# A change to a kernel

A Trainium2 kernel in Tile for eight cores. Each change is traced through the code before it is run; then its result is given, and at the end why.

## The inputs

From the reference program:

~~~python
kernel_name = 'mk_prb_d1_jaxref_r8_4fb7e9'
~~~

The reference program's inputs, by name, type and shape, before any split over the cores:

~~~text
L0_attn_x: bfloat16 [1, 2048, 128]
L0_attn_w_qkv: bfloat16 [3072, 128]
L0_attn_w_fproj: bfloat16 [64, 32]
L0_attn_b_fproj: bfloat16 [64]
L0_attn_w_out: bfloat16 [128, 1024]
L0_attn_b_out: bfloat16 [128]
L0_ffn_w_router: bfloat16 [8, 128]
L0_ffn_w_gate: bfloat16 [256, 128]
L0_ffn_w_down: bfloat16 [8, 128, 256]
~~~

## The kernel

This version passes the check below. Parts that the changes do not touch are left out, as marked.

~~~python
import numpy as np
import ml_dtypes
from concourse import mybir
import concourse.bass as bass
from concourse.libnrt import PhysicalAddress
from concourse.replica_groups import get_dma_mask_from_physical, logical_to_physical_core_id
F = mybir.ActivationFunctionType
A = mybir.AluOpType
AX = mybir.AxisListType
BF = mybir.dt.bfloat16
F32 = mybir.dt.float32
N = 2048
D = 128
NT = 16
HD = 64
NE = 8
CAP = 320
EPS = 1e-5
SAFE = 1e25
def input_shard_spec():
    return {}
def _tables():
    bf = ml_dtypes.bfloat16
    pos = (np.arange(128)[None, :] * NT + np.arange(NT)[:, None]).reshape(-1).astype(np.float32)
    freqs = (10000.0 ** (-np.arange(0, HD, 2, dtype=np.float32) / HD)).astype(np.float32)
    ang = (pos[None, :] * freqs[:, None]).astype(np.float64)
    cos = np.repeat(np.cos(ang), 2, axis=0)
    sin = np.repeat(np.sin(ang), 2, axis=0)
    cs = np.stack([np.tile(cos, (2, 1)), np.tile(sin, (2, 1))], axis=1)
    ff = np.arange(1, 17, dtype=np.float64)
    fa = pos[None, :].astype(np.float64) * ff[:, None]
    four = np.concatenate([np.sin(fa), np.cos(fa), np.ones((1, N))], axis=0)
    ident = np.eye(128)
    tri = np.triu(np.ones((128, 128)), 1)
    return cs.astype(bf), four.astype(bf), np.concatenate([ident, tri], axis=1).astype(bf)
def _peers(arm):
    first = arm.logical - arm.logical % 8
    phys = [logical_to_physical_core_id(first + r, arm.node_id_4) for r in range(8)]
    return arm.logical % 8, arm.pa.phys, phys
def kernel(tc, ins, outs):
# ... lines 41 to 55 left out
    PE, ACT = mybir.EngineType.PE, mybir.EngineType.Activation
    DVE, POOL = mybir.EngineType.DVE, mybir.EngineType.Pool
    with (
        tc.sbuf_pool(name="const", bufs=1) as cp,
        tc.sbuf_pool(name="work", bufs=2) as wk,
        tc.psum_pool(name="ps", bufs=2) as ps,
    ):
        nc.scalar.preload_act_table_set("natural_log_exp_and_others")
        S = [ps.tile([128, 2, 512], F32, tag=f"s{k}", bufs=1, name=f"s{k}") for k in range(3)]
        O = ps.tile([128, 512], F32, tag="o", bufs=1, name="o")
        X = ps.tile([128, 512], F32, tag="x", bufs=1, name="x")
        bank = [X[:]]
        def slot(dt=F32):
            return bank[0] if dt == F32 else bank[0].bitcast(dt)
        xt = cp.tile([128, 9, D], BF, name="xt")
        xb = cp.tile([128, 2, D], BF, name="xb")
        xv = x[0, :, :].rearrange("(p i) d -> p i d", i=NT)
        cm = cp.tile([128, 256], BF, name="cm")
        ident = cm[:, 0:128]
        tri = cm[:, 128:256]
        wqk = cp.tile([128, 3, D], BF, name="wqk")
        cs = cp.tile([128, 2, N], BF, name="cs")
        four = cp.tile([33, N], BF, name="four")
        wfs = cp.tile([64, 32], BF, name="wfs")
        wft = cp.tile([33, 128], BF, name="wft")
        wos = cp.tile([128, 8, D], BF, name="wos")
        wgs = cp.tile([128, 2, D], BF, name="wgs")
        wrs = cp.tile([8, D], BF, name="wrs")
        wds = cp.tile([128, NE, 256], BF, name="wds")
        bo = cp.tile([128, D], BF, name="bo")
        def ldx(c):
            nc.sync.dma_start(out=xt[:, 4 * c : 4 * c + 4, :], in_=xv[:, 4 * c : 4 * c + 4, :])
        def ldcs(c, q=nc.sync):
            q.dma_start(out=cs[:, :, 512 * c : 512 * c + 512], in_=cs_d[:, :, 512 * c : 512 * c + 512])
# ... lines 90 to 116 left out
        epsb = cp.tile([128, 1], F32, name="epsb")
        vaug = cp.tile([128, NT, 2, 65], BF, name="vaug")
        wT = cp.tile([128, 5, 128], BF, name="wT")
        st = cp.tile([128, 9, 6], F32, name="st")
        mv = cp.tile([128, 9, 2], F32, name="mv")
        rstd = cp.tile([128, 9], F32, name="rstd")
        recall = cp.tile([128, NT, 2], F32, name="recall")
        xn = cp.tile([128, 9, D], BF, name="xn")
        xnT = cp.tile([128, N], BF, name="xnT")
        fenc = cp.tile([128, N], BF, name="fenc")
        qT = cp.tile([128, N], BF, name="qT")
        kT = cp.tile([128, N], BF, name="kT")
        recvA = cp.tile([128, 8, 256], BF, name="recvA")
        recvB = cp.tile([128, 8, 544], BF, name="recvB")
        flags = recvB[:, 0, 512:544].rearrange("p (i h) -> p i h", h=2)
        resall = cp.tile([128, 8, 2, D], BF, name="resall")
        res = cp.tile([128, 2, D], BF, name="res")
        base = cp.tile([128, 2, D], F32, name="base")
        woT = cp.tile([128, 8, D], BF, name="woT")
        lgE = cp.tile([128, NT, NE], F32, name="lgE")
        comb = cp.tile([128, NT, NE], F32, name="comb")
        wrT = cp.tile([128, NE], BF, name="wrT")
        wgT = cp.tile([128, 256], BF, name="wgT")
        wdT = cp.tile([128, 2, NE, D], BF, name="wdT")
        ones = cp.tile([128, 1], BF, name="ones")
# ... lines 142 to 144 left out
        warm = cp.tile([128, 512], BF, name="warm")
# ... lines 146 to 150 left out
        def stats(c):
            for i in range(4 * c, 4 * c + 4):
                nc.vector.bn_stats(st[:, i, :], xt[:, i, :])
            for i in range(4 * c, 4 * c + 4):
                nc.vector.bn_aggr(mv[:, i, :], st[:, i, :])
        def head_weights(tw):
            nc.scalar.copy(wT[:, 0:3, :], tw[:, 0:384].rearrange("p (j d) -> p j d", j=3))
            src = tw[:, 0:256].rearrange("p (g i two) -> p g i two", g=4, two=2)
            dst = wT[:, 3:5, :].rearrange("p j (h two i) -> p (j h) two i", h=2, two=2)
            nc.scalar.mul(dst[:, :, 0, :], src[:, :, :, 1], -1.0)
            nc.scalar.copy(dst[:, :, 1, :], src[:, :, :, 0])
        def rs(i0, i1):
            sl = slice(i0, i1)
            lv = wk.tile([128, i1 - i0], F32, name=f"lv{i1 - i0}")
            nc.scalar.activation(lv[:], mv[:, sl, 1], F.Ln, bias=epsb[:])
            nc.scalar.activation(rstd[:, sl], lv[:], F.Exp, scale=-0.5)
        def norm(i, eng):
            eng.tensor_scalar(
                xn[:, i, :], xt[:, i, :], mv[:, i, 0:1], rstd[:, i : i + 1], op0=A.subtract, op1=A.mult
            )
        def xtr_mm(dst, c):
            for j in range(4):
                nc.tensor.transpose(dst[:, 128 * j : 128 * j + 128], xn[:, 4 * c + j, :], ident)
        def fe_mm(dst, c):
            nc.tensor.matmul(dst, wft[:], four[:, 512 * c : 512 * c + 512], start=True, stop=True)
        def proj(ps_ap, j, sl):
            nc.tensor.matmul(ps_ap, wT[:, j, :], xnT[:, sl], start=True, stop=True)
        def rope_u(c, j, dst):
            sl = slice(256 * c, 256 * c + 256)
            pa = slot()
            proj(pa[:, 0:256], j, sl)
            proj(pa[:, 256:512], 3 + j, sl)
            t1 = wk.tile([128, 2, 256], BF, name="t1")
            nc.vector.tensor_tensor(
                out=t1[:], in0=pa.rearrange("p (a c) -> p a c", a=2), in1=cs[:, :, sl], op=A.mult
            )
            t3 = wk.tile([128, 256], BF, name="t3")
            nc.vector.tensor_tensor(out=t3[:], in0=t1[:, 0, :], in1=fenc[:, sl], op=A.add)
            nc.vector.tensor_tensor(out=dst[:, sl], in0=t3[:], in1=t1[:, 1, :], op=A.add)
        def v_mm(dst, c):
            for j in range(4):
                i = 4 * c + j
                nc.tensor.matmul(
                    dst[:, 128 * j : 128 * j + 128], xnT[:, 128 * i : 128 * i + 128], wT[:, 2, :], start=True, stop=True
                )
        v_done = set()
        def v_out(src, c, copy):
            v_done.add(c)
            copy(vaug[:, 4 * c : 4 * c + 4, :, 0:64], src.rearrange("p (i h d) -> p i h d", i=4, h=2))
        def vproj(c):
            pv = slot()
            v_mm(pv, c)
            v_out(pv, c, nc.vector.tensor_copy)
        def exact():
            with tc.sbuf_pool(name="exact", bufs=1) as ep:
                xa = ep.tile([128, NT, D], BF, name="xa")
                acc = ep.tile([128, NT, D], F32, name="acc")
                w3 = ep.tile([128, 3, D], BF, name="w3")
                qt = ep.tile([128, 128], BF, name="qt")
                wor = ep.tile([128, 128], BF, name="wor")
                fo = ep.tile([128, NT, D], BF, name="fo")
                pe = ep.tile([128, 2, 1024], BF, name="pe")
                pT = ep.tile([128, NT, 128], BF, name="pT")
                on = ep.tile([128, 2, 64], BF, name="on")
                oT = ep.tile([128, 128], BF, name="oTx")
                sm = ep.tile([128, 8], F32, name="sm")
                ht = ep.tile([128, 2, 128], BF, name="ht")
                eg = ep.tile([128, 2, 128], F32, name="eg")
                ye = ep.tile([128, NE, D], F32, name="yx")
                nc.sync.dma_start(out=xa[:], in_=xv)
                with tc.For_i(0, NT, 1) as i:
# ... lines 222 to 229 left out
                    nc.scalar.activation(eg[:], ph, F.Exp, scale=-1.0)
                    nc.vector.tensor_scalar(eg[:], eg[:], 1.0, None, op0=A.add)
                    nc.vector.reciprocal(eg[:], eg[:])
                    nc.vector.tensor_tensor(out=ht[:], in0=ph, in1=eg[:], op=A.mult)
# ... lines 234 to 240 left out
                    nc.vector.tensor_tensor(
                        out=ye[:], in0=S[1][:].rearrange("p g (e d) -> p (g e) d", d=D),
                        in1=comb[:, row, :].rearrange("p o e -> p (o e)").unsqueeze(2).to_broadcast([128, NE, D]), op=A.mult,
                    )
                    for n in (4, 2, 1):
# ... lines 246 to 248 left out
                with tc.For_i(0, 8, 1) as r:
# ... lines 250 to 259 left out
                    for c in range(8):
                        for j, dst in ((0, qT), (1, kT)):
                            rope_u(c, j, dst)
                    for c in range(4):
                        vproj(c)
                    with tc.For_i(0, N, 128) as q:
                        nc.vector.tensor_copy(qt[:], qT[:, bass.ds(q, 128)])
                        for h in range(2):
                            hs = slice(64 * h, 64 * h + 64)
                            for c in range(4):
                                nc.tensor.matmul(
# ... lines 271 to 273 left out
                            for k in range(2):
                                nc.vector.tensor_reduce(
                                    sm[:, k : k + 1], S[k][:].rearrange("p a b -> p (a b)"), axis=AX.X, op=A.max
                                )
                            nc.vector.tensor_tensor(out=sm[:, 2:3], in0=sm[:, 0:1], in1=sm[:, 1:2], op=A.max)
                            nc.vector.tensor_scalar(sm[:, 3:4], sm[:, 2:3], -0.125, None, op0=A.mult)
                            for k in range(2):
                                nc.scalar.activation(
                                    pe[:, k, :], S[k][:].rearrange("p a b -> p (a b)"), F.Exp,
                                    bias=sm[:, 3:4], scale=0.125, accum_out=sm[:, 4 + k : 5 + k],
                                )
                            tp = S[2][:].bitcast(BF).rearrange("p a b -> p (a b)")
                            for t in range(NT):
                                nc.tensor.transpose(
                                    tp[:, 128 * t : 128 * t + 128], pe[:, t // 8, 128 * (t % 8) : 128 * (t % 8) + 128], ident
                                )
                            nc.vector.tensor_copy(pT[:].rearrange("p t q -> p (t q)"), tp)
# ... lines 291 to 295 left out
                            nc.vector.reciprocal(sm[:, 7:8], sm[:, 6:7])
                            nc.vector.tensor_scalar(on[:, h, :], O[:, 0:64], sm[:, 7:8], None, op0=A.mult)
                        to = S[2][:].bitcast(BF)[:, 0, 0:128]
                        nc.tensor.transpose(to, on[:].rearrange("p h d -> p (h d)"), ident)
# ... lines 300 to 305 left out
        BLOCKS = [(0, 3), (3, 3), (6, 3), (9, 3), (12, 2), (14, 1), (15, 1)]
        NB = len(BLOCKS)
# ... lines 308 to 312 left out
        ):
            sem_a, sem_r, sem_b, sem_x = cc.sems[0], cc.sems[1], cc.sems[2:5], cc.sems[5]
            def warmup(dst, n):
                for _ in range(n):
                    nc.tensor.matmul(dst, warm[:, 0:128], warm[:], start=True, stop=True)
            def bn(i):
                nc.vector.bn_stats(st[:, i, :], xt[:, i, :])
            def ag(i):
                nc.vector.bn_aggr(mv[:, i, :], st[:, i, :])
            def tt(out, in0, in1, op):
                nc.vector.tensor_tensor(out=out, in0=in0, in1=in1, op=op)
# ... lines 324 to 351 left out
            pa = S[0]
            proj(pa[:, 0, :], 0, slice(0, 512))
            proj(pb[:, 0, :], 3, slice(0, 512))
            proj(pa[:, 1, :], 1, slice(0, 512))
            proj(pb[:, 1, :], 4, slice(0, 512))
            fe_mm(O[:], 0)
            v_mm(X[:], 0)
# ... lines 359 to 363 left out
            mine = cp.tile([128, 128], BF, name="mine")
            for i in range(6, 8):
                norm(i, nc.gpsimd)
            qb = wk.tile([128, 512], BF, name="qb", bufs=1)
            kb = wk.tile([128, 512], BF, name="kb", bufs=1)
# ... lines 369 to 378 left out
            c1, c2, c3 = (cp.tile([128, 512], BF, name=f"c{k}") for k in range(3))
            d1, d2, d3 = (cp.tile([128, 512], BF, name=f"d{k}") for k in range(3))
            qa, qz, ka, kz = slice(0, 384), slice(384, 512), slice(0, 256), slice(256, 512)
            tt(c1[:, qa], pa[:, 0, qa], cs[:, 0, qa], A.mult)
            tt(d1[:, ka], pa[:, 1, ka], cs[:, 0, ka], A.mult)
# ... lines 384 to 388 left out
            tt(d3[:, ka], d1[:, ka], d2[:, ka], A.add)
            tt(qT[:, qa], c3[:, qa], fenc[:, qa], A.add)
            tt(kT[:, ka], d3[:, ka], fenc[:, ka], A.add)
            tt(d1[:, kz], pa[:, 1, kz], cs[:, 0, kz], A.mult)
# ... lines 393 to 400 left out
            def rest_of_q():
                tt(c3[:, qz], c1[:, qz], c2[:, qz], A.add)
                tt(qT[:, qz], c3[:, qz], fenc[:, qz], A.add)
            def pieces(n, t):
                at, out = 0, []
                while at < 4:
                    kt, u = divmod(4 * t + at, n)
                    m = min(n - u, 4 - at)
                    out.append((at, kt, u, m))
                    at += m
                return out
            def qk(j):
                b, t = steps[j]
                i0, n = BLOCKS[b]
                s = S[(j + 2) % 3]
                for c, kt, u, m in pieces(n, t):
                    for h in range(2):
                        nc.tensor.matmul(
                            s[:, h, 128 * c : 128 * (c + m)],
                            kT[64 * h : 64 * h + 64, 128 * kt : 128 * kt + 128],
                            qT[64 * h : 64 * h + 64, 128 * (i0 + u) : 128 * (i0 + u + m)],
                            start=True,
                            stop=True,
                        )
                p = wk.tile([128, 2, 512], BF, name="p", bufs=16)
                nc.scalar.activation(p[:], s[:], F.Exp, scale=0.125)
                return p
            def av(b, p, t):
                i0, n = BLOCKS[b]
                for c, kt, u0, m in pieces(n, t):
                    for h in range(2):
                        for u in range(u0, u0 + m):
                            cc0 = 128 * (c + u - u0)
                            nc.tensor.matmul(
                                O[:, 65 * (h * n + u) : 65 * (h * n + u) + 65],
                                p[:, h, cc0 : cc0 + 128],
                                vaug[:, kt, h, :],
                                start=(kt == 0 and u == 0 and h == 0),
                                stop=(kt == NT - 1),
                                skip_group_check=True,
                            )
            def finish_dve(b):
                i0, n = BLOCKS[b]
                rec = recall[:, i0 : i0 + n, :].rearrange("p u h -> p h u")
                on = wk.tile([128, n, 2, 64], BF, name=f"on{n}")
# ... lines 446 to 454 left out
            def guard(i0, n):
                rec = recall[:, i0 : i0 + n, :]
                ge = wk.tile([128, n, 2], F32, name=f"ge{n}")
                nc.vector.tensor_scalar(ge[:], rec, 1.0 / SAFE, None, op0=A.is_ge)
                nc.vector.scalar_tensor_tensor(
                    out=flags[:, i0 : i0 + n, :], in0=rec, scalar=SAFE, in1=ge[:], op0=A.is_le, op1=A.mult
                )
            def finish_pe(b, on):
                i0, n = BLOCKS[b]
                to = slot(BF)
                for u in range(n):
# ... lines 466 to 468 left out
                if b < 4:
                    oT = wk.tile([128, 384], BF, name="oT")
# ... lines 471 to 479 left out
                for arm in tc.SwitchCoreId([POOL]):
                    me, here, phys = _peers(arm)
                    if b < 4:
                        runs = {}
                        for u in range(n):
                            runs.setdefault((i0 + u) // 2, []).append(u)
                        for to_r, us in runs.items():
                            c0 = 128 * ((i0 + us[0]) % 2)
                            src = oT[:, 128 * us[0] : 128 * us[-1] + 128]
                            dst = recvA[:, me, c0 : c0 + 128 * len(us)]
                            if to_r == me:
                                nc.gpsimd.tensor_copy(dst, src)
                                if us[-1] + i0 == 2 * me + 1:
                                    inc = sum(
                                        get_dma_mask_from_physical(phys[r], here).bit_count()
                                        for r in range(8)
# ... lines 496 to 508 left out
                    elif me == 0:
                        c1 = 544 if b == NB - 1 else c0 + 128 * n
                        inc = sum(get_dma_mask_from_physical(phys[r], here).bit_count() for r in range(1, 8))
                        cc.wait_inc(sem_b[b - 4], inc, acquire=[recvB[:, :, c0:c1]])
                    else:
# ... lines 514 to 524 left out
            def project_own():
# ... lines 526 to 538 left out
                for arm in tc.SwitchCoreId([POOL]):
                    me, here, phys = _peers(arm)
                    if me == 0:
                        nc.gpsimd.tensor_copy(resall[:, 0, :, :], res[:])
                        inc = sum(get_dma_mask_from_physical(phys[r], here).bit_count() for r in range(1, 8))
                        cc.wait_inc(sem_r, inc, acquire=[resall[:]])
                    else:
# ... lines 546 to 555 left out
            def project(b):
                i0, n = BLOCKS[b]
                c0 = 128 * (i0 - 12)
                pp = slot()
# ... lines 560 to 568 left out
                fo = wk.tile([128, n, D], BF, name=f"fo{n}")
# ... lines 570 to 575 left out
                nc.sync.dma_start(out=ov_out[:, i0 : i0 + n, :], in_=fo[:])
            rt = {}
            def r_weights():
                tr = slot(BF)
                nc.tensor.transpose(tr[:, 0:8], wrs[:], ident[0:8, 0:8])
                for a in range(2):
                    nc.tensor.transpose(tr[:, 128 + 128 * a : 256 + 128 * a], wgs[:, a, :], ident)
                nc.vector.tensor_copy(wrT[:], tr[:, 0:8])
                nc.vector.tensor_copy(wgT[:], tr[:, 128:384])
            lg = cp.tile([128, NT, NE], F32, name="lg")
            mx = [cp.tile([128, NT], F32, name=f"m{k}") for k in range(2)]
            sel = cp.tile([128, NT, NE], BF, name="sel")
            eqs = [cp.tile([128, NT, NE], BF, name=f"eq{k}") for k in range(2)]
            rank = cp.tile([128, NE], BF, name="rank")
            for e in range(NE):
                nc.gpsimd.memset(rank[:, e : e + 1], float(NE - e))
            lg2 = cp.tile([128, NT, NE], F32, name="lg2")
            fmx = [cp.tile([128, NT], BF, name=f"fm{k}") for k in range(2)]
            def first_max(k, cur):
                eq, bc = eqs[k], [128, NT, NE]
                tt(eq[:], cur[:], mx[k][:].unsqueeze(2).to_broadcast(bc), A.is_ge)
                tt(eq[:], eq[:], rank[:].unsqueeze(1).to_broadcast(bc), A.mult)
                nc.vector.tensor_reduce(fmx[k][:], eq[:], axis=AX.X, op=A.max)
                tt(eq[:], eq[:], fmx[k][:].unsqueeze(2).to_broadcast(bc), A.is_equal)
            def r_logits():
                pl = slot()
                for i in range(NT):
                    nc.tensor.matmul(
                        pl[:, 8 * i : 8 * i + 8], xnT[:, 128 * i : 128 * i + 128], wrT[:], start=True, stop=True
                    )
                nc.vector.tensor_copy(lg[:], pl[:, 0:128].rearrange("p (i e) -> p i e", e=NE))
            def r_first():
                nc.vector.tensor_reduce(mx[0][:], lg[:], axis=AX.X, op=A.max)
                tt(lgE[:], lg[:], mx[0][:].unsqueeze(2).to_broadcast([128, NT, NE]), A.subtract)
                first_max(0, lg)
            def r_second():
                nc.scalar.activation(lgE[:], lgE[:], F.Exp)
                nc.vector.scalar_tensor_tensor(
                    out=lg2[:], in0=eqs[0][:], scalar=-1e30, in1=lg[:], op0=A.mult, op1=A.add
                )
                nc.vector.tensor_reduce(mx[1][:], lg2[:], axis=AX.X, op=A.max)
                first_max(1, lg2)
            def r_sum():
                nc.gpsimd.tensor_tensor(out=sel[:], in0=eqs[0][:], in1=eqs[1][:], op=A.add)
                inc = cp.tile([128, NT, NE], BF, name="inc")
                nc.gpsimd.memset(inc[:, 0, :], 0.0)
                for i in range(1, NT):
                    nc.gpsimd.tensor_tensor(out=inc[:, i, :], in0=inc[:, i - 1, :], in1=sel[:, i - 1, :], op=A.add)
                tot = cp.tile([128, NE], BF, name="tot")
                nc.gpsimd.tensor_tensor(out=tot[:], in0=inc[:, NT - 1, :], in1=sel[:, NT - 1, :], op=A.add)
                rt["v"] = (tot, inc, sel)
            def r_place():
                tot, inc, sel = rt["v"]
                pq = slot()
                nc.tensor.matmul(pq[:, 0:8], tri, tot[:], start=True, stop=True)
                room = cp.tile([128, NE], F32, name="room")
                nc.vector.tensor_copy(room[:], pq[:, 0:8])
                posn = cp.tile([128, NT, NE], F32, name="posn")
                nc.vector.tensor_tensor(
                    out=posn[:], in0=inc[:], in1=room[:].unsqueeze(1).to_broadcast([128, NT, NE]), op=A.add
                )
                nc.vector.scalar_tensor_tensor(
                    out=posn[:], in0=posn[:], scalar=float(CAP), in1=sel[:], op0=A.is_lt, op1=A.mult
                )
                gsum = cp.tile([128, NT], F32, name="gsum")
                nc.vector.tensor_reduce(gsum[:], lgE[:], axis=AX.X, op=A.add)
                nc.vector.tensor_tensor(out=comb[:], in0=lgE[:], in1=posn[:], op=A.mult)
                ksum = cp.tile([128, NT], F32, name="ksum")
                nc.vector.tensor_reduce(ksum[:], comb[:], axis=AX.X, op=A.add)
                nc.vector.scalar_tensor_tensor(
                    out=ksum[:], in0=gsum[:], scalar=1e-6, in1=ksum[:], op0=A.mult, op1=A.add
                )
                nc.vector.reciprocal(ksum[:], ksum[:])
                nc.vector.tensor_tensor(
                    out=comb[:], in0=comb[:], in1=ksum[:].unsqueeze(2).to_broadcast([128, NT, NE]), op=A.mult
                )
            def f_wd(g):
                td = slot(BF)
                for k in range(8):
                    a, e = k % 2, 4 * g + k // 2
                    nc.tensor.transpose(td[:, 128 * k : 128 * k + 128], wds[:, e, 128 * a : 128 * a + 128], ident)
                nc.vector.tensor_copy(
                    wdT[:, :, 4 * g : 4 * g + 4, :], td.rearrange("p (e a d) -> p a e d", a=2, d=128)
                )
            hT = cp.tile([128, 2, 256], BF, name="hT")
            co = cp.tile([128, 2, NE], F32, name="co")
            sg = cp.tile([128, 512], F32, name="sg")
            hs = cp.tile([128, 512], F32, name="hs")
            xo = cp.tile([128, 256], BF, name="xo")
            hid = []
            def f_hidden():
                ph = slot()
                for a in range(2):
                    nc.tensor.matmul(
                        ph[:, 256 * a : 256 * a + 256], wgT[:, 128 * a : 128 * a + 128], xo[:], start=True, stop=True
                    )
                hid.append(ph)
            def f_exp():
                ph = hid[0]
                nc.scalar.activation(sg[:], ph, F.Exp, scale=-1.0)
                nc.vector.tensor_copy(hs[:], ph)
            def f_silu(k):
                sl = slice(128 * k, 128 * k + 128)
                if k == 0:
                    nc.vector.tensor_scalar(sg[:], sg[:], 1.0, None, op0=A.add)
                nc.vector.reciprocal(sg[:, sl], sg[:, sl])
                nc.gpsimd.tensor_tensor(
                    out=hT[:].rearrange("p a t -> p (a t)")[:, sl], in0=hs[:, sl], in1=sg[:, sl], op=A.mult
                )
            def f_own():
                nc.vector.tensor_copy(xo[:], xnT[:, bass.ds(vpid * 256, 256)])
                nc.gpsimd.tensor_tensor(
                    out=base[:], in0=xb[:], in1=bo[:].unsqueeze(1).to_broadcast([128, 2, D]), op=A.add
                )
            ye = [cp.tile([128, NE, D], F32, name=f"ye{j}") for j in range(2)]
            def f_down(j, g):
                if j == 0 and g == 0:
                    nc.vector.tensor_copy(co[:], comb[:, bass.ds(vpid * 2, 2), :])
                py = slot()
                for a in range(2):
                    nc.tensor.matmul(
                        py,
                        hT[:, a, 128 * j : 128 * j + 128],
                        wdT[:, a, 4 * g : 4 * g + 4, :].rearrange("p e d -> p (e d)"),
                        start=(a == 0),
                        stop=(a == 1),
                    )
                y = ye[j]
                nc.vector.tensor_tensor(
                    out=y[:, 4 * g : 4 * g + 4, :],
                    in0=py.rearrange("p (e d) -> p e d", d=D),
                    in1=co[:, j, 4 * g : 4 * g + 4].unsqueeze(2).to_broadcast([128, 4, D]),
                    op=A.mult,
                )
                if g == 1:
                    for n in (4, 2, 1):
                        nc.gpsimd.tensor_tensor(out=y[:, 0:n, :], in0=y[:, 0:n, :], in1=y[:, n : 2 * n, :], op=A.add)
                    nc.gpsimd.tensor_tensor(out=base[:, j, :], in0=base[:, j, :], in1=y[:, 0, :], op=A.add)
            def wo():
                tq = slot(BF)
                for r in range(8):
                    nc.tensor.transpose(tq[:, 128 * r : 128 * r + 128], wos[:, r, :], ident)
                nc.vector.tensor_copy(woT[:].rearrange("p r d -> p (r d)"), tq)
            def fe_late(c):
                pf = slot()
                fe_mm(pf, c)
                nc.vector.tensor_copy(fenc[:, 512 * c : 512 * c + 512], pf)
            steps = [(b, t) for h in range(4) for b in range(2) for t in range(3 * h, 3 * h + 3)]
            steps += [(b, t) for b in range(2, NB) for t in range(4 * BLOCKS[b][1])]
            where = {s: k for k, s in enumerate(steps)}
            av_order = sorted(steps)
            NS = len(steps)
            tm = {}
            LAT = 220
            pe, act, dve, xfree, ofree = 0, 0, 1150, 480, 0
            mode = 0
            end = []
            p_of = {}
            n_av = 0
            units, chains = [], []
            def ux(f, cost, evac, more=0, ready=lambda: 0, sets=None, then=None, gives=None):
                units.append((f, cost, evac, more, ready, sets, then, gives))
            def ch(f, cost, ready, sets=None, lat=0):
                chains.append((f, cost, ready, sets, lat))
            def ev(*names, lat=0):
                return lambda: max(tm.get(n, 10**9) for n in names) + lat
            def rope_x(c, j, dst, *ready):
                ux(lambda: rope_u(c, j, dst), 270, 600, 650, ev(*ready) if ready else (lambda: 0), gives=(j, c))
            def q1():
                rope_u(2, 0, qT)
                rest_of_q()
            ux(q1, 270, 600, 1050, gives=(0, 2))
            rope_x(2, 1, kT)
            rope_x(3, 1, kT)
            have = {(0, 0): 0, (1, 0): 0, (1, 1): 1150}
            ux(lambda: vproj(1), 270, 600)
            ux(lambda: fe_late(2), 270, 600, sets=("fe2", 0), gives=("fe", 2))
            tm["x"] = 5000
            rope_x(4, 1, kT, "x", "fe2")
            rope_x(5, 1, kT, "x", "fe2")
            ux(lambda: vproj(2), 270, 600, ready=ev("x"))
            ux(lambda: fe_late(3), 270, 600, sets=("fe3", 0), gives=("fe", 3))
            rope_x(6, 1, kT, "x", "fe3")
            rope_x(7, 1, kT, "x", "fe3")
            ux(lambda: vproj(3), 270, 600, ready=ev("x"))
            ux(r_weights, 200, 500, sets=("rw", 0))
            rope_x(3, 0, qT)
            rope_x(4, 0, qT, "x", "fe2")
            ux(r_logits, 530, 200, ready=ev("x", "rw"), sets=("lg", 0))
            ch(r_first, 1500, ev("lg"), "first")
            ch(r_second, 1900, ev("first"), "second")
            ch(r_sum, 0, ev("second"), "sum", 5500)
            ch(f_own, 250, ev("x"), "own")
            ux(f_hidden, 270, 600, ready=ev("own", "rw"), sets=("hid", 0), then=f_exp)
            ch(lambda: f_silu(0), 1350, ev("hid"))
            for k in range(1, 4):
                ch(lambda k=k: f_silu(k), 870, ev("hid"), f"silu{k}", 700)
            rope_x(5, 0, qT, "x", "fe2")
            ux(r_place, 30, 100, 2200, ready=ev("sum"), sets=("place", 0))
            ux(lambda: f_wd(0), 530, 600, sets=("wd0", 0))
            ux(lambda: f_wd(1), 530, 600, sets=("wd1", 0))
            rope_x(6, 0, qT, "x", "fe3")
            rope_x(7, 0, qT, "x", "fe3")
            ux(wo, 530, 600, sets=("wo", 0))
            for j in range(2):
                for g in range(2):
                    ux(lambda j=j, g=g: f_down(j, g), 530, 600, 80, ready=ev("place", "silu3", "wd0", "wd1"),
                       sets=("down", 4500))
            ux(project_own, 530, 400, ready=ev("down", "fin3", "wo"))
            bank[0] = X[:]
            log = []
            def on_pe(cost, scores, at=0):
                nonlocal pe, mode
                pe = max(pe, at) + cost + (110 if mode != scores else 0)
                mode = scores
            def needs(j):
                if j >= NS:
                    return set()
                b, t = steps[j]
                ps_ = pieces(BLOCKS[b][1], t)
                need = {(1, kt // 2) for _, kt, _, _ in ps_}
                need |= {(0, (BLOCKS[b][0] + u + k) // 2) for _, _, u, m in ps_ for k in range(m)}
                need |= {("fe", c // 2) for _, c in need if c > 3}
                need.discard((0, 1))
                return need
            def qk_ready(j):
                if j >= NS:
                    return 10**9
                return max([have.get(n, 10**9) for n in needs(j)] + [end[j - 3] + LAT if j > 2 else 0])
            def b_of(j):
                return steps[j][0]
            def do_qk():
                nonlocal act
                j = len(end)
                on_pe(265, 1, qk_ready(j))
                p_of[steps[j]] = qk(j)
                if pe + LAT > act + 50:
                    log.append(("GAP", j, pe + LAT - act))
                act = max(act, pe + LAT) + 904
                end.append(act)
            def av_ready():
                if n_av == NS:
                    return 10**9
                b, t = s = av_order[n_av]
                if where[s] >= len(end) or any(kt // 4 not in v_done for _, kt, _, _ in pieces(BLOCKS[b][1], t)):
                    return 10**9
                return max(end[where[s]] + LAT, ofree if t == 0 else 0)
            def do_av():
                nonlocal n_av, dve, ofree
                b, t = s = av_order[n_av]
                on_pe(265, 0)
                av(b, p_of.pop(s), t)
                n_av += 1
                if t == 4 * BLOCKS[b][1] - 1:
                    on = finish_dve(b)
                    dve = max(dve, pe + LAT) + 750
                    ofree = dve + LAT
                    units.insert(
                        0, (lambda: finish_pe(b, on), 30 * 3, 350, 0, lambda at=ofree: at, (f"fin{b}", 3000), None, f"F{b}")
                    )
            def do_unit(k):
                nonlocal dve, xfree, act
                f, cost, evac, more, ready, sets, then, gives = units.pop(k)
                f()
                on_pe(cost, 0)
                if then is f_exp:
                    act = max(act, pe + LAT) + 478
                    then()
                    dve = max(dve, act + LAT)
                dve = max(dve, pe + LAT) + evac
                xfree = dve + LAT
                dve += more
                have[gives] = dve + LAT
                if sets:
                    tm[sets[0]] = dve + LAT + sets[1]
            def do_chain(k):
                nonlocal dve
                f, cost, ready, sets, lat = chains.pop(k)
                f()
                dve = max(dve, pe) + cost
                if sets:
                    tm[sets] = dve + lat
            def filler():
                for _ in range(3):
                    nc.tensor.matmul(
                        O[:, 390:512], warm[:, 0:128], warm[:, 0:122], start=False, stop=True, skip_group_check=True
                    )
            while len(end) < NS:
                j = len(end)
                for k, c in enumerate(chains):
                    left = 99 if n_av == NS else 4 * BLOCKS[av_order[n_av][0]][1] - av_order[n_av][1]
                    if c[2]() <= pe and dve <= pe + 100 and (left > 3 or c[1] == 0):
                        do_chain(k)
                        break
                ready = qk_ready(j)
                late = (end[-1] if end else 0) - LAT - 265
                pair = qk_ready(j + 1) <= max(pe, ready) + 265 + 300
                due = max(late - 265 * pair, ready)
                if due <= pe:
                    do_qk()
                    if pair:
                        do_qk()
                    continue
                soon = set().union(*(needs(i) for i in range(j, j + 5))) - set(have)
                k = next((k for k, u in enumerate(units) if u[4]() <= pe and u[7] in soon), None)
                rush = k is not None
                if not rush:
                    k = next((k for k, u in enumerate(units) if u[4]() <= pe), None)
                if (
                    k is not None
                    and xfree <= pe + 50
                    and (rush or (dve <= pe + 500 and pe + units[k][1] < due + 150))
                ):
                    log.append(("X", len(end), units[k][7] or units[k][0].__code__.co_names[:1], pe, dve, due))
                    do_unit(k)
                elif pe + 265 < due + 50 and av_ready() <= pe + 50:
                    do_av()
                elif due - pe > 400 and pe > ofree and mode == 0 and pe > 3000:
                    filler()
                    pe += 200
                elif pair and ready <= pe and qk_ready(j + 1) <= pe + 315:
                    do_qk()
                    do_qk()
                else:
                    pe += min(50, due - pe)
            print("END", pe, act, dve, n_av, len(units), [u[7] for u in units], len(chains))
            while n_av < NS or units:
                if n_av < NS:
                    do_av()
                while units:
                    do_unit(0)
            print(*log, sep="\n")
            for b in range(4, NB):
                bank[0] = S[(b + 1) % 3][:, 0, :]
# ... lines 910 to 912 left out
            low = cp.tile([1, 1], F32, name="low")
            bad = cp.tile([1, 1], mybir.dt.int32, name="bad")
            nc.vector.tensor_reduce(low[:], pg[0:1, 0, 0:256], axis=AX.X, op=A.min)
            nc.vector.tensor_scalar(bad[:], low[:], 127.5, None, op0=A.is_lt)
        unsafe = nc.values_load(bad[0:1, 0:1], min_val=0, max_val=1)
        with tc.If(unsafe > 0):
            exact()
~~~

## The check

Each version is built for the chip and then run in the instruction-level simulator with its race detector on. The run must end, and the outputs must be finite and agree with the reference within bounds. A version can fail by a data race, a semaphore race, a deadlock, NaN or inf, wrong values, a read of memory that it has not written, or a refusal by the build. The simulator fills memory that was never written with NaN and refuses most reads of bytes that still belong to an earlier tile. Tile gives a tile its slot at its first write; tiles of one tag take their slots in the order in which the code first writes them, while other ready work may be reordered; a deadlock over slots is found when the kernel is built. The race detector takes semaphore waits and drains, with what follows from them, as order. Queue order serves between TensorE's matmuls and transposes, except in the row-tile case below; on another engine it does not order a compute instruction's write after an earlier compute instruction's read, whatever the distance. It also counts as data races, when nothing orders them, two engines on one PSUM bank and 32-partition quadrant, reads included; two matmuls from different row tiles of one tiling mode into one bank and quadrant; and two Pool instructions in which different Q7 cores both read or both write the same 16 partitions, the cores being counted from each operand's start partition. A wait on an engine's compute instruction covers its earlier compute instructions. Most reads of SBUF or PSUM bytes last written under another tensor's name are refused, padding included.

## Change 1, to the kernel above

~~~diff
--- before.py
+++ after.py
@@ -422,7 +422,7 @@
                             start=True,
                             stop=True,
                         )
-                p = wk.tile([128, 2, 512], BF, name="p", bufs=16)
+                p = wk.tile([128, 2, 512], BF, name="p", bufs=20)
                 nc.scalar.activation(p[:], s[:], F.Exp, scale=0.125)
                 return p
             def av(b, p, t):
@@ -591,6 +591,8 @@
                 nc.gpsimd.memset(rank[:, e : e + 1], float(NE - e))
             lg2 = cp.tile([128, NT, NE], F32, name="lg2")
             fmx = [cp.tile([128, NT], BF, name=f"fm{k}") for k in range(2)]
+            def top(k, cur):
+                nc.vector.tensor_reduce(mx[k][:], cur[:], axis=AX.X, op=A.max)
             def first_max(k, cur):
                 eq, bc = eqs[k], [128, NT, NE]
                 tt(eq[:], cur[:], mx[k][:].unsqueeze(2).to_broadcast(bc), A.is_ge)
@@ -605,16 +607,14 @@
                     )
                 nc.vector.tensor_copy(lg[:], pl[:, 0:128].rearrange("p (i e) -> p i e", e=NE))
             def r_first():
-                nc.vector.tensor_reduce(mx[0][:], lg[:], axis=AX.X, op=A.max)
+                top(0, lg)
                 tt(lgE[:], lg[:], mx[0][:].unsqueeze(2).to_broadcast([128, NT, NE]), A.subtract)
-                first_max(0, lg)
             def r_second():
                 nc.scalar.activation(lgE[:], lgE[:], F.Exp)
                 nc.vector.scalar_tensor_tensor(
                     out=lg2[:], in0=eqs[0][:], scalar=-1e30, in1=lg[:], op0=A.mult, op1=A.add
                 )
-                nc.vector.tensor_reduce(mx[1][:], lg2[:], axis=AX.X, op=A.max)
-                first_max(1, lg2)
+                top(1, lg2)
             def r_sum():
                 nc.gpsimd.tensor_tensor(out=sel[:], in0=eqs[0][:], in1=eqs[1][:], op=A.add)
                 inc = cp.tile([128, NT, NE], BF, name="inc")
@@ -624,24 +624,27 @@
                 tot = cp.tile([128, NE], BF, name="tot")
                 nc.gpsimd.tensor_tensor(out=tot[:], in0=inc[:, NT - 1, :], in1=sel[:, NT - 1, :], op=A.add)
                 rt["v"] = (tot, inc, sel)
+            posn = cp.tile([128, NT, NE], F32, name="posn")
             def r_place():
                 tot, inc, sel = rt["v"]
                 pq = slot()
                 nc.tensor.matmul(pq[:, 0:8], tri, tot[:], start=True, stop=True)
                 room = cp.tile([128, NE], F32, name="room")
                 nc.vector.tensor_copy(room[:], pq[:, 0:8])
-                posn = cp.tile([128, NT, NE], F32, name="posn")
                 nc.vector.tensor_tensor(
                     out=posn[:], in0=inc[:], in1=room[:].unsqueeze(1).to_broadcast([128, NT, NE]), op=A.add
                 )
+            gsum = cp.tile([128, NT], F32, name="gsum")
+            ksum = cp.tile([128, NT], F32, name="ksum")
+            def r_keep():
+                _, _, sel = rt["v"]
                 nc.vector.scalar_tensor_tensor(
                     out=posn[:], in0=posn[:], scalar=float(CAP), in1=sel[:], op0=A.is_lt, op1=A.mult
                 )
-                gsum = cp.tile([128, NT], F32, name="gsum")
                 nc.vector.tensor_reduce(gsum[:], lgE[:], axis=AX.X, op=A.add)
                 nc.vector.tensor_tensor(out=comb[:], in0=lgE[:], in1=posn[:], op=A.mult)
-                ksum = cp.tile([128, NT], F32, name="ksum")
                 nc.vector.tensor_reduce(ksum[:], comb[:], axis=AX.X, op=A.add)
+            def r_gates():
                 nc.vector.scalar_tensor_tensor(
                     out=ksum[:], in0=gsum[:], scalar=1e-6, in1=ksum[:], op0=A.mult, op1=A.add
                 )
@@ -675,9 +678,7 @@
                 nc.scalar.activation(sg[:], ph, F.Exp, scale=-1.0)
                 nc.vector.tensor_copy(hs[:], ph)
             def f_silu(k):
-                sl = slice(128 * k, 128 * k + 128)
-                if k == 0:
-                    nc.vector.tensor_scalar(sg[:], sg[:], 1.0, None, op0=A.add)
+                sl = slice(64 * k, 64 * k + 64)
                 nc.vector.reciprocal(sg[:, sl], sg[:, sl])
                 nc.gpsimd.tensor_tensor(
                     out=hT[:].rearrange("p a t -> p (a t)")[:, sl], in0=hs[:, sl], in1=sg[:, sl], op=A.mult
@@ -745,42 +746,46 @@
                 rope_u(2, 0, qT)
                 rest_of_q()
             ux(q1, 270, 600, 1050, gives=(0, 2))
+            have = {(0, 0): 0, (1, 0): 0, (1, 1): 1150}
             rope_x(2, 1, kT)
             rope_x(3, 1, kT)
-            have = {(0, 0): 0, (1, 0): 0, (1, 1): 1150}
-            ux(lambda: vproj(1), 270, 600)
+            ux(lambda: vproj(1), 270, 600, gives=("v", 1))
+            ux(r_weights, 200, 500, sets=("rw", 0))
             ux(lambda: fe_late(2), 270, 600, sets=("fe2", 0), gives=("fe", 2))
             tm["x"] = 5000
+            ch(f_own, 250, ev("x"), "own")
+            ux(f_hidden, 270, 600, ready=ev("own", "rw"), sets=("hid", 0), then=f_exp)
             rope_x(4, 1, kT, "x", "fe2")
             rope_x(5, 1, kT, "x", "fe2")
-            ux(lambda: vproj(2), 270, 600, ready=ev("x"))
+            ux(r_logits, 530, 200, ready=ev("x", "rw"), sets=("lg", 0))
+            ux(lambda: vproj(2), 270, 600, ready=ev("x"), gives=("v", 2))
             ux(lambda: fe_late(3), 270, 600, sets=("fe3", 0), gives=("fe", 3))
             rope_x(6, 1, kT, "x", "fe3")
             rope_x(7, 1, kT, "x", "fe3")
-            ux(lambda: vproj(3), 270, 600, ready=ev("x"))
-            ux(r_weights, 200, 500, sets=("rw", 0))
+            ux(lambda: vproj(3), 270, 600, ready=ev("x"), gives=("v", 3))
             rope_x(3, 0, qT)
             rope_x(4, 0, qT, "x", "fe2")
-            ux(r_logits, 530, 200, ready=ev("x", "rw"), sets=("lg", 0))
-            ch(r_first, 1500, ev("lg"), "first")
-            ch(r_second, 1900, ev("first"), "second")
-            ch(r_sum, 0, ev("second"), "sum", 5500)
-            ch(f_own, 250, ev("x"), "own")
-            ux(f_hidden, 270, 600, ready=ev("own", "rw"), sets=("hid", 0), then=f_exp)
-            ch(lambda: f_silu(0), 1350, ev("hid"))
-            for k in range(1, 4):
-                ch(lambda k=k: f_silu(k), 870, ev("hid"), f"silu{k}", 700)
-            rope_x(5, 0, qT, "x", "fe2")
-            ux(r_place, 30, 100, 2200, ready=ev("sum"), sets=("place", 0))
+            ch(r_first, 540, ev("lg"), "first")
+            ch(lambda: first_max(0, lg), 1120, ev("first"), "max0")
+            ch(r_second, 550, ev("max0"), "second")
+            ch(lambda: first_max(1, lg2), 1120, ev("second"), "max1")
+            ch(r_sum, 0, ev("max1"), "sum", 5500)
+            ch(lambda: nc.vector.tensor_scalar(sg[:], sg[:], 1.0, None, op0=A.add), 340, ev("hid"), "sg")
+            for k in range(8):
+                ch(lambda k=k: f_silu(k), 440, ev("sg"), f"silu{k}", 700)
+            ux(r_place, 30, 100, 330, ready=ev("sum"), sets=("place", 0))
+            ch(r_keep, 1000, ev("place"), "keep")
+            ch(r_gates, 650, ev("keep"), "gates")
             ux(lambda: f_wd(0), 530, 600, sets=("wd0", 0))
             ux(lambda: f_wd(1), 530, 600, sets=("wd1", 0))
+            rope_x(5, 0, qT, "x", "fe2")
+            for j in range(2):
+                for g in range(2):
+                    ux(lambda j=j, g=g: f_down(j, g), 530, 600, 80, ready=ev("gates", "silu7", "wd0", "wd1"),
+                       sets=("down", 4500))
+            ux(wo, 530, 600, sets=("wo", 0))
             rope_x(6, 0, qT, "x", "fe3")
             rope_x(7, 0, qT, "x", "fe3")
-            ux(wo, 530, 600, sets=("wo", 0))
-            for j in range(2):
-                for g in range(2):
-                    ux(lambda j=j, g=g: f_down(j, g), 530, 600, 80, ready=ev("place", "silu3", "wd0", "wd1"),
-                       sets=("down", 4500))
             ux(project_own, 530, 400, ready=ev("down", "fin3", "wo"))
             bank[0] = X[:]
             log = []
@@ -852,6 +857,7 @@
                 nonlocal dve
                 f, cost, ready, sets, lat = chains.pop(k)
                 f()
+                log.append(("C", f.__name__, pe, dve, cost))
                 dve = max(dve, pe) + cost
                 if sets:
                     tm[sets] = dve + lat
@@ -864,7 +870,7 @@
                 j = len(end)
                 for k, c in enumerate(chains):
                     left = 99 if n_av == NS else 4 * BLOCKS[av_order[n_av][0]][1] - av_order[n_av][1]
-                    if c[2]() <= pe and dve <= pe + 100 and (left > 3 or c[1] == 0):
+                    if c[2]() <= pe and dve <= pe + 250 and (left > 2 or c[1] == 0):
                         do_chain(k)
                         break
                 ready = qk_ready(j)
@@ -876,7 +882,11 @@
                     if pair:
                         do_qk()
                     continue
-                soon = set().union(*(needs(i) for i in range(j, j + 5))) - set(have)
+                soon = set().union(*(needs(i) for i in range(j, j + 7)))
+                for s in av_order[n_av : n_av + 3]:
+                    if where[s] < j + 2:
+                        soon |= {("v", kt // 4) for _, kt, _, _ in pieces(BLOCKS[s[0]][1], s[1])}
+                soon -= set(have)
                 k = next((k for k, u in enumerate(units) if u[4]() <= pe and u[7] in soon), None)
                 rush = k is not None
                 if not rush:
@@ -884,7 +894,7 @@
                 if (
                     k is not None
                     and xfree <= pe + 50
-                    and (rush or (dve <= pe + 500 and pe + units[k][1] < due + 150))
+                    and (rush or (dve <= pe + 800 and pe + units[k][1] < due + 150))
                 ):
                     log.append(("X", len(end), units[k][7] or units[k][0].__code__.co_names[:1], pe, dve, due))
                     do_unit(k)
~~~

### Trace

1. Hunks in order.
- `p` goes from `bufs=16` to `bufs=20`, pool `wk`, SBUF.
- `top(k, cur)` is added. `r_first` and `r_second` call it and lose their `first_max` calls.
- `posn`, `gsum` and `ksum` move out to `cp.tile` calls in the kernel scope. `r_place` is cut into `r_place`, `r_keep` and `r_gates`.
- `f_silu` slices 64 columns and loses its `+1` step.
- The unit and chain lists are reordered, new chains are added, and `gives=("v", c)` appears.
- `do_chain` logs. The chain gate, the `soon` window and the unit gate change.

2. Space for `p`. One tile is 2*512*2 = 2048 bytes per partition, so growth is 8192 bytes. Printed `cp` tiles add up to about 99 KB, `p` is now 40,960 bytes, other `wk` tiles about 12 KB, and `exact` about 32 KB. That is near 184 KB against about 208 KiB usable, as the Trainium skill gives for SBUF. Some lines are left out, but the margin is over 20 KB.

3. Could `p` run out of slots and lock up? Blocks 0 and 1 interleave over 24 steps while `av_order` takes all 12 of block 0 first, so block 1 holds up to 12 tiles plus a lag. Postponing `vproj(2)` behind `f_hidden` and `r_logits` could lengthen the lag, and 20 slots add room. Were the count exceeded, the waiting Exp would need the oldest `av`. That matmul reads an already written `p` and `vaug`, and does not depend on the new `p`, so other ready work can advance. The change gives this path more room, not less.

4. Top-two selection. Chain order: `r_first` sets "first", `first_max(0, lg)` needs "first" and sets "max0", `r_second` needs "max0", `first_max(1, lg2)` needs "second", `r_sum` needs "max1". Who writes `eqs[0]` before `r_second` reads it? `first_max(0, lg)`, traced earlier because `ev` returns 10**9 for a missing name. `mx[1]` is written by `top(1, lg2)` before `first_max(1, lg2)`. `lgE` is subtracted in `r_first` and exponentiated in `r_second`. The arithmetic is the same instruction sequence as before.

5. Capacity part. `r_place` needs "sum", so `rt["v"]` exists. It writes `posn` = `inc` + `room`. `r_keep` needs "place": it thresholds `posn` in place, writes `gsum`, `comb` and `ksum`. `r_gates` needs "keep" and finishes `ksum` and `comb`. `f_down` now needs "gates". Its first call, j=0 and g=0, copies `co` from `comb`, after the reciprocal scaling. Every operand is SBUF on VectorE, and the only PSUM read is `pq`, one input of a copy. The moved tiles keep one allocation each, first written in these functions.

6. SiLU part. `f_exp` writes all 512 columns of `sg` and `hs` directly after `f_hidden`. The new "sg" chain adds 1.0 over the whole tile once. For k=0 the slice is 0:64, for k=3 it is 192:256, for k=7 it is 448:512. Eight slices cover the 512 columns of `hT` exactly. Could `silu7` be set before another slice is traced? All eight share `ev("sg")` and the scan takes the first ready chain with the same gate, cost 440 each, so k=7 is popped last. `f_down` waits for "silu7". The Pool multiply uses SBUF operands only, starting at partition 0, so each core stays in its own 16 partitions.

7. Earlier `f_own` and `f_hidden`. `f_own` needs "x", the same planner condition as before; "x" is a constant 5000. The exchange that fills late `xnT` is in left-out lines. Those writes, if they stand before the planner, are traced before any position of this chain, and the `rope_x(4, ...)` units rely on the same mark. `f_hidden` also needs "rw", so `wgT` is written by `r_weights`. `f_down` alone adds to `base` later, so moving its initialisation earlier loses nothing.

8. Units still meet their inputs? `rope_x(4, 1)` and `(5, 1)` need "fe2"; 6 and 7 need "fe3". The list still has both fe units. `rope_x(5, 0)` sits later, but `needs` adds `(0, 5)` and `qk_ready` is 10**9 without it, so a score step cannot precede its q. `vproj` stays guarded by `v_done` in `av_ready`. `project_own` keeps "down", "fin3" and "wo"; all have producers.

9. The `soon` code. `for s in av_order[n_av : n_av + 3]` binds a kernel-scope `s`; `qk`, `do_av` and `av_ready` have their own `s`, and `where` was built by a comprehension. Near the end the slice only gets shorter. `("v", 0)` may enter `soon`, but no unit has that key. `have` is assigned before the loop and closed over. `f.__name__` exists for plain functions and lambdas alike.

10. Can the planner spin? When no unit is taken, `pe += min(50, due - pe)` with `due > pe` always moves on. A required unit counts as `rush`, which drops the `dve` condition and leaves only `xfree <= pe + 50`, met as `pe` grows.

11. The tail runs `do_unit(0)` without testing `ready`, and chains are never flushed. Could `r_gates` be left over, so that `co` reads an unfinished `comb`, or `rt["v"]` be missing? NS = 24 + 4*(3+3+2+1+1) = 64 steps at 904 is about 58,000. New chain costs total 250+540+1120+550+1120+340+8*440+1000+650 = 9090. Unit and finish work on VectorE is near 32,000. The sum is about 41,000, so there is slack. The router path now starts earlier, its latency of 5500 after `r_sum` fits, and the chain gate is looser (`pe + 250`, `left > 2`) with smaller pieces. All chains should be taken well before step 64.

12. PSUM. Every reordered unit takes `X` through `slot()` and Tile orders users by bank. `f_hidden` is followed at once by its two readers, so the next user of `X` is traced behind them. `filler` still touches only `O[:, 390:512]`, beyond the 65*6 = 390 columns in use. No matmul flag changed.

13. Cross-core waits. `finish_pe` and `project_own` keep their bodies (partly left out). The same trace serves all cores, and `project_own` still follows "fin3". The added Pool work contains no wait on a peer, so no new cross-core cycle appears.

14. Weighing. The riskiest new access is `f_down` reading `comb` and `hT` after the work was cut into chains that the tail does not flush. `ready=ev("gates", "silu7", "wd0", "wd1")` closes it inside the loop, and the time budget of step 11 makes a leftover unlikely, though the loop was not counted to its end. Nothing traced leads to a fault, so the forecast is a pass.

Verdict before the run: it passes the check (chance of passing: 86 in 100).

### Result

The version passed the check.

## Why change 1 passed

A near version deadlocked:

~~~text
concourse.bass_interp.DeadlockException: Deadlock detected!
Tile p_614 (needed by I-615, InstActivation from kernel.py::426) is waiting for a slot of tag 'p' (without tag= or offset=, a tile's tag is its name) of pool 'work' (bufs=16); all of that tag's slots are held by p_363, p_369, p_398, p_454, p_460, p_502, p_508, p_519, p_525, p_539, p_545, p_580, p_586, p_596, p_602, p_608.
If the tiles on a line above must be live at the same time, raise bufs= for their tag or give some of them another tag.
Core 0, ins I-651, InstActivation from kernel.py::426 deadlocked waiting for instruction I-615, InstActivation from kernel.py::426 to start in instruction I-651
[cut]
~~~

From that version to this one:

~~~diff
--- before.py
+++ after.py
@@ -423,5 +423,5 @@
                             stop=True,
                         )
-                p = wk.tile([128, 2, 512], BF, name="p", bufs=16)
+                p = wk.tile([128, 2, 512], BF, name="p", bufs=20)
                 nc.scalar.activation(p[:], s[:], F.Exp, scale=0.125)
                 return p
@@ -750,5 +750,5 @@
             rope_x(2, 1, kT)
             rope_x(3, 1, kT)
-            ux(lambda: vproj(1), 270, 600)
+            ux(lambda: vproj(1), 270, 600, gives=("v", 1))
             ux(r_weights, 200, 500, sets=("rw", 0))
             ux(lambda: fe_late(2), 270, 600, sets=("fe2", 0), gives=("fe", 2))
@@ -759,9 +759,9 @@
             rope_x(5, 1, kT, "x", "fe2")
             ux(r_logits, 530, 200, ready=ev("x", "rw"), sets=("lg", 0))
-            ux(lambda: vproj(2), 270, 600, ready=ev("x"))
+            ux(lambda: vproj(2), 270, 600, ready=ev("x"), gives=("v", 2))
             ux(lambda: fe_late(3), 270, 600, sets=("fe3", 0), gives=("fe", 3))
             rope_x(6, 1, kT, "x", "fe3")
             rope_x(7, 1, kT, "x", "fe3")
-            ux(lambda: vproj(3), 270, 600, ready=ev("x"))
+            ux(lambda: vproj(3), 270, 600, ready=ev("x"), gives=("v", 3))
             rope_x(3, 0, qT)
             rope_x(4, 0, qT, "x", "fe2")
@@ -883,5 +883,9 @@
                         do_qk()
                     continue
-                soon = set().union(*(needs(i) for i in range(j, j + 5))) - set(have)
+                soon = set().union(*(needs(i) for i in range(j, j + 7)))
+                for s in av_order[n_av : n_av + 3]:
+                    if where[s] < j + 2:
+                        soon |= {("v", kt // 4) for _, kt, _, _ in pieces(BLOCKS[s[0]][1], s[1])}
+                soon -= set(have)
                 k = next((k for k, u in enumerate(units) if u[4]() <= pe and u[7] in soon), None)
                 rush = k is not None
~~~

The weak place is the pool of score tiles. `do_qk()` takes a new `p` for every step, while `av` frees one only when `do_av()` is called. `av_ready()` returns `10**9` until the needed `kt // 4` is in `v_done`.

In the near version, the three `vproj` units had no `gives`. `u[7] in soon` could not pick them, and they waited for an idle gap in list order. `vproj(2)` also stood behind `f_hidden` and `r_logits`. The planner could keep emitting scores, and its `qk_ready` never looks at the slots of `p`.

The message shows the end of that: 16 named tiles hold all slots of tag `p`, `p_614` waits for one (I-615), and I-651 waits for I-615 to start. The rest of the cycle is cut. Likely the `av` matmuls that would release a slot stand behind score matmuls whose `S` banks wait for those Exps.

Three differences separate the passing version from the deadlock. `bufs=20` gives four more slots. The window of `needs` grows from five steps to seven, so units that later scores need can be rushed sooner. `gives=("v", c)`, with the loop over `av_order[n_av : n_av + 3]`, makes a missing V block urgent, which drops the VectorE and due-time conditions. No run shows which of the three is needed or suffices alone. The deciding rule, that a write to a new tile waits for a free slot of its tag, comes from the message.

On a chip. No chip run of this version is shown, and a pass in the simulator leaves that open.

The trace in hindsight. Step 3 picked the right place and noted that 20 slots add room, but its safety argument is false. It says the `av` "does not depend on the new `p`, so other ready work can advance". The near version ran out at 16 slots and deadlocked, so an exceeded count can be fatal. Steps 9 and 10 checked the `soon` code for names and progress, without tying it to the release of `p`. Recounts hold: 8192 bytes of growth, 64 steps, chain costs of 9090. Steps 7 and 13 rest partly on left-out lines, and step 11 on an estimate of planner time. The pass settles for this version the doubts about slots and leftover chains. It does not show the peak number of `p` tiles.

To carry over. When a hand-written planner's units or gates are reordered, count how many tiles of each tag it can emit before the work that frees them is emitted, and compare that peak with `bufs`. Do not assume that later ready work will resolve a shortage.
